# A change to a kernel

A Trainium2 kernel in raw Bass. Each change is traced through the code before it is run; then its result is given, and at the end why.

## The inputs

From the reference program:

~~~python
kernel_name = 'mk_seq_preln_d2_jaxref_r8_4a1d2a'
~~~

The reference program's inputs, by name, type and shape:

~~~text
L0_attn_hidden_states: float32 [2, 1024, 128]
L0_attn_Wq: float32 [128, 128]
L0_attn_bq: float32 [128]
L0_attn_Wk: float32 [128, 128]
L0_attn_bk: float32 [128]
L0_attn_Wv: float32 [128, 128]
L0_attn_bv: float32 [128]
L0_attn_rel_bias: float32 [32, 16]
L0_ffn_W_r: float32 [128, 128]
L0_ffn_W_k: float32 [128, 128]
L0_ffn_W_v: float32 [128, 128]
L0_ffn_mu_r: float32 [128]
L0_ffn_mu_k: float32 [128]
L1_attn_lmlg: float32 [128]
L1_attn_theta: float32 [128]
L1_attn_last_conv_init: float32 [128]
L1_attn_ln_w: float32 [128]
L1_attn_ln_b: float32 [128]
L1_attn_w1: float32 [128, 512]
L1_attn_b1: float32 [512]
L1_attn_w2: float32 [512, 128]
L1_attn_b2: float32 [128]
L1_ffn_gate_w: float32 [8, 128]
L1_ffn_w1: float32 [8, 352, 128]
L1_ffn_w3: float32 [8, 352, 128]
L1_ffn_w2: float32 [8, 128, 352]
~~~

## The kernel

This version passes the check below. Parts that the changes do not touch are left out, as marked.

~~~python
import concourse.bass as bass
from concourse import mybir
from concourse.alu_op_type import AluOpType as ALU
from contextlib import ExitStack
import numpy as np
F32 = mybir.dt.float32
F32R = mybir.dt.float32r
BF16 = mybir.dt.bfloat16
U32 = mybir.dt.uint32
ACT = mybir.ActivationFunctionType
AX = mybir.AxisListType
B, S, D = 2, 1024, 128
H = 16
DH = D // H
NB = 32
NBLK = S // 128
PAIRS = B * H // 2
BAND = 32
EPS = 1e-5
DIAG, EDGE, STEP, BASED = 0, 256, 416, 544
# ... lines 21 to 23 left out
ROW_STEP = 48
ROW_MAX = 51
# ... lines 26 to 31 stand in the diff
                  * np.float32(16)).astype(np.int32)
    return np.where(n < 16, n, np.minimum(large, NB - 1))
def bias_selectors():
    sel = np.zeros((NB, WCOLS), np.float32)
    for at, distances, base in ((DIAG, range(-127, 128), 0), (EDGE, range(1, 160), NB - 1), (STEP, [BAND] * 128, 0),
                                (BASED, range(-127, 128), NB - 1)):
# ... lines 38 to 41 left out
def step_rows():
    rows = np.zeros((14, 2 * S), np.float32)
# ... lines 44 to 48 left out
    rows[13, 160:176] = np.tile(np.arange(NBLK), 2)
    rows[13, 176:192] = np.tile(np.arange(NBLK), 2) + np.repeat(np.arange(2) - 64, NBLK)
    return rows
class Pair:
    def __init__(self, turn, r):
        self.turn, self.r = turn, r
        self.set = r % 3
        self.use = r // 3 + turn
# ... lines 57 to 61 left out
class Chain:
    def __init__(self, eng, sem, base=0):
        self.eng, self.sem, self.base, self.k = eng, sem, base, 0
    def mark(self, ins):
        self.k += 1
        return ins.then_inc(self.sem, 1)
    def settle(self):
        self.eng.wait_ge(self.sem, self.base + self.k)
AHEAD = 6
MAX_AT = 12
RING = 2 * 16 + 1
KB_BUFS = 4
# ... lines 74 to 79 stand in the diff
    if slot == 2 * MAX_AT:
        return None
    return divmod(slot - (1 if slot > 2 * MAX_AT else 0), 2)
def context_rows_out(sp, p, CT, CD, ctx_out):
    for a in range(2):
        for half in range(2):
            g = 32 * (2 * a + half)
            sp.dma_start(CD[bass.ds(p.n, 1), a, :, half * 512:half * 512 + 512].rearrange("o c t -> (o c) t"),
                         CT[g:g + VW, p.set, :]).then_inc(ctx_out[p.set], 16)
def context_in(sp, b, XT, XN, CD, ctx_in):
    at = b * (H * VW * S)
# ... lines 91 to 97 stand in the diff
    QD, KD = dram("q_parts", (B * D, 3, S), BF16), dram("k_parts", (B * D, 3, S), BF16)
    WD, WPD = dram("bias_vectors", (2 * H, WCOLS - EDGE)), dram("bias_parts", (2 * H, 3, NPARTS), BF16)
    SD = dram("step_rows", (2 * H, 5, S), BF16)
    MD = dram("row_maxima", (PAIRS, 2, 2, S), BF16)
    def sb(name, shape, dt=F32):
        return ctx.enter_context(nc.sbuf_tensor("sb_" + name, shape, dt))
    def pb(name, shape):
        return ctx.enter_context(nc.psum_tensor(name, shape, F32))
    def sem(name):
        return ctx.enter_context(nc.semaphore(name))
# ... lines 108 to 111 left out
    KRB = sb("key_rows_b", [5, 2 * S], BF16)
    DELTA = sb("far_bias", [128, 2 * H])
# ... lines 114 to 120 stand in the diff
    QO, KO = sb("q_operand", [128, 3, S], BF16), sb("k_operand", [128, 3, 2 * S], BF16)
    TT, TP = sb("bias_tables", [128, 3, 2, 160]), sb("bias_table_parts", [96, 3, 2, 192], BF16)
    VB = sb("v_operand", [128, 3, 2, NBLK, 32])
    P = sb("probs", [128, KB_BUFS, 2, S])
    KR, WR = P[0:5, 3, :, :].rearrange("r c t -> r (c t)"), P[0:2 * H, 2, 0, 0:BASED]
# ... lines 126 to 128 left out
    MR = sb("max_rows", [32, 128], BF16)
    PA = [pb(f"psA{n}", [128, 512]) for n in range(3)]
    PB = pb("psB", [128, 4 * 512])
    PV = pb("psV", [128, 512])
    names = ("w_in bias_in flip_in rows_in half_ready x_ve x_rstd xn_ready xt_psum xt_ready q_psum k_psum v_psum "
             "q_full k_full q_high k_high q_rest0 k_rest0 q_mid0 k_mid0 q_low0 k_low0 q_rest1 k_rest1 q_mid1 k_mid1 "
# ... lines 135 to 146 stand in the diff
    K_BANKS = (quarter(1), PA[0][:], quarter(1), quarter(0))
    V_BANKS = (quarter(2), PA[1][:], quarter(2), quarter(1))
    x_v = x.rearrange("b (n p) d -> p (b n) d", p=128)
    def load_keys(eng, p, heads=range(2)):
        for a in heads:
            at = p.n * (16 * 3 * S) + a * DH * 3 * S
# ... lines 153 to 158 left out
        do_pair(Pair(0, 0), first=True)
# ... lines 160 to 255 left out
        def do_pair(p, first=False, left=2):
# ... lines 257 to 279 left out
    def _(pool):
# ... lines 281 to 300 left out
        for c in (2, 3):
            for full, parts, high, rest, mid, low, out in ((QF, QP, "q_high", "q_rest1", "q_mid1", "q_low1", q_out),
# ... lines 303 to 306 left out
                pool.tensor_tensor(full, full, hi, ALU.subtract).then_inc(s[rest], 1)
                pool.wait_ge(s[rest], c - 1)
                pool.tensor_copy(mi, full).then_inc(s[mid], 1)
                pool.wait_ge(s[mid], c - 1)
                pool.tensor_tensor(lo, full, mi, ALU.subtract).then_inc(s[low], 1)
        pool.wait_ge(s["flip_in"], 32)
        pool.wait_ge(s["xn_ready"], 16)
        pool.tensor_tensor(X[:], X[:], BV[:].rearrange("p (o d) -> p o d", o=1).to_broadcast([128, 16, D]), ALU.add
                           ).then_inc(bv_added, 1)
# ... lines 316 to 326 stand in the diff
        for n in range(2):
            act.dma_start(REL[:, H * n:H * n + H], rel).then_inc(s["bias_in"], 16)
        act.dma_start(KR, rows_d[0:5, :]).then_inc(s["rows_in"], 16)
        act.wait_ge(s["rows_in"], 16)
        nc.scalar.copy(KRB[:], KR).then_inc(s["key_rows"], 1)
        act.wait_ge(s["w_psum"], 1)
        nc.scalar.copy(W[:, 0:512], PA[0][0:2 * H, :])
        nc.scalar.copy(W[:, 512:WCOLS], PA[1][0:2 * H, 0:WCOLS - 512]).then_inc(s["w_copied"], 1)
        nc.scalar.copy(DELTA[:], PA[2][:, 0:2 * H]).then_inc(s["far_ready"], 1)
        act.wait_ge(s["w_in"], 16 * 6)
        nc.scalar.activation(BQS[:], BQ[:], ACT.Identity, scale=DH ** -0.5).then_inc(s["bq_scaled"], 1)
# ... lines 338 to 369 left out
        def do_pair(p, first=False, left=2):
            for j in range(2 * NBLK):
                kb, a = j // 2, j % 2
                act.wait_ge(s["b_ready"], p.n * 16 + (j + 1))
# ... lines 374 to 381 left out
                ins.then_inc(s["exp_done"], 1)
                if j == 2 and not first:
# ... lines 384 to 390 stand in the diff
        pe.wait_ge(s["bias_in"], 16 * 3)
        for at, out in ((0, PA[0]), (512, PA[1])):
# ... lines 393 to 405 left out
        def project(c, what="qkv"):
# ... lines 407 to 421 left out
                nc.tensor.matmul(K_BANKS[c], WK[:], xt, start=True, stop=True).then_inc(s["k_psum"], 1)
# ... lines 423 to 437 left out
        def scores(turn, j, p, t, half, fresh=False):
# ... lines 439 to 471 left out
        def values(p, kb, piece):
            pe.wait_ge(s["exp_done"], p.n * 16 + (2 * kb + 2))
            at = 256 * piece
# ... lines 475 to 487 left out
        def max_transpose(turn, p, last=False):
            if not last:
                free_bank(turn, 2 * MAX_AT)
# ... lines 491 to 496 stand in the diff
        pe.wait_ge(s["flip_ready"], 4)
        pe.wait_ge(s["key_copies"], 32)
        pe.wait_ge(s["k_high"], 2)
        pe.wait_ge(s["v_read"], 2)
        for t in range(16 + AHEAD):
            turn, j = (Pair(0, -2), t + 16 - AHEAD) if t < AHEAD else (Pair(0, -1), t - AHEAD)
# ... lines 503 to 513 left out
        def do_pair(p, first=False, left=2):
            for j in range(2 * NBLK):
# ... lines 516 to 525 left out
                if not first:
                    for kb, piece in VALUES_AFTER.get(j, ()):
# ... lines 528 to 533 stand in the diff
                values(Pair(0, 15), kb, piece)
    @block.vector
    def _(dve):
        own = Chain(dve, s["own_v"])
# ... lines 538 to 602 left out
        def pair_max(p):
            dve.wait_ge(s["a_used"], p.n * 32 + 32)
            nc.vector.tensor_reduce(M[:], MX[:, p.set, :, :, :], AX.X, ALU.max).then_inc(s["m_step"], 1)
# ... lines 606 to 610 left out
            dve.wait_ge(s["m_step"], p.n * 2 + 2)
            nc.vector.scalar_tensor_tensor(MHL[:, 1, :, :], M[:], -1.0, MHL[:, 0, :, :],
                                           ALU.mult, ALU.subtract).then_inc(s["max_parts"], 1)
# ... lines 614 to 618 left out
        def do_pair(p, first=False, left=2):
            for j in range(2 * NBLK):
                q, t = next_tile(p, j, left)
                if q:
                    tile_max(q, t)
# ... lines 624 to 636 stand in the diff
      "turn3": 46, "xmt": 47, "logits": 48, "top": 49, "gap": 50, "gates": 51}
LAST = START[-1] + AT["gates"] + 3
TILES = 2 * SLOT_TILES
# ... lines 640 to 644 left out
def tail_weights(nc, ctx, w):
    def sb(name, shape, dt=F32):
        return ctx.enter_context(nc.sbuf_tensor("wt_" + name, shape, dt))
    t = {"r": sb("r", [D, D]), "k": sb("k", [D, D]), "v": sb("v", [D, D]),
         "mu": sb("mu", [D, 2]), "rows": sb("rows", [128, 6, D]), "ln": sb("ln", [D, 2]), "l1": sb("l1", [D, FF]),
         "b1": sb("b1", [128, 4]), "l2": sb("l2", [128, 4, D]), "gate": sb("gate", [D, NE]),
         "iota": sb("iota", [128, NE]), "tri": sb("tri", [128, 128]), "numbers": sb("numbers", [128, 192]), "lane": sb("lane", [128, 1]),
         "w1": sb("w1", [D, NE, HID]), "w3": sb("w3", [D, NE, HID]), "w2": sb("w2", [128, NE, 3, D])}
    loads = [(t["r"][:], w["W_r"]), (t["k"][:], w["W_k"]), (t["v"][:], w["W_v"]),
# ... lines 654 to 664 left out
    for n, name in enumerate(("lmlg", "theta", "init", "ln_w", "ln_b", "b2")):
        loads.append((t["rows"][:, n, :], w[name].partition_broadcast(128)))
# ... lines 667 to 678 stand in the diff
        return [ctx.enter_context(nc.semaphore(f"t_{name}{k}")) for k in range(n)]
    pos_ready, xm_out = sems("pos_ready", 2), sems("xm_out", CH)
    x_in, y_out = sems("x_in", RING_X), sems("y_out", RING_Y)
    y_in, stored = sems("y_in", 4), sems("stored", 2)
    ve_ready, rstd_ready, nb_ready = (sems(n, CH) for n in ("ve", "rstd", "nb"))
    XMD = [nc.dram_tensor(f"rows_x{h}", (S, D), F32, kind="Internal").ap() for h in range(2)]
# ... lines 685 to 693 stand in the diff
    XM = XN_ALL
    RS, ST = per_chunk("rs", [128, 64]), per_chunk("st", [128, 4, 6])
# ... lines 696 to 705 stand in the diff
    RW, EW = sb("rw", [128, 16]), sb("ew", [128, 16])
    E1, E2 = sb("e1", [128, 16, NE]), sb("e2", [128, 16, NE])
    E12 = sb("e12", [128, 2, HALF + 1, NE], BF16)
    TL, CUM, BASE, OH = (sb(n, [128, 2, NE]) for n in ("tl", "cum", "base", "one8"))
# ... lines 710 to 720 left out
    BANK = [ctx.enter_context(nc.psum_tensor(f"bank{n}", [128, 512], F32)) for n in range(8)]
    R0, R1 = BANK[0::2], BANK[1::2]
    U_PS, V_PS, HX_PS, Y_PS = BANK[0:4]
    RANK, WHO_PS = (R1[1], R1[3]), (R0[1], R0[3])
# ... lines 725 to 730 stand in the diff
        return tile[:].rearrange("p g d -> p (g d)")
# ... lines 732 to 738 stand in the diff
        n = slot - TILES_FROM - 2
# ... lines 740 to 743 left out
    def _(sp):
        context_rows_out(sp, Pair(0, 15), CT, CD, ctx_out)
        for n in range(3):
            sp.wait_ge(ctx_out[n], 64 + 64 * (6 - (n > 0)))
        context_in(sp, 1, XT, XN_ALL, CD, ctx_in)
        def rows_out(c):
            sp.wait_ge(s["xm"], c + 1)
# ... lines 751 to 760 left out
        def half_out(h):
            for n in range(4):
                i = HALF * h + 2 * n
                sp.wait_ge(s["weights"], CH + i // 2 + 1)
                sp.dma_start(out_v[:, i:i + 2, :], X[:, i:i + 2, :]).then_inc(stored[h], 16)
# ... lines 766 to 773 left out
    def _(pool):
        own = Chain(pool, s["own_p"])
        own.mark(pool.memset(MHALF[:], -0.5))
        own.mark(pool.memset(ONES[:], 1.0))
# ... lines 778 to 788 stand in the diff
        def gather(n):
# ... lines 790 to 798 left out
        def scatter(n):
            h, k = divmod(n, SLOT_TILES)
            pool.wait_ge(s["ys"], n + 1)
            pool.indirect_dma_start(YD[h], bass.IndirectOffsetOnAxis(PLACE[h][:, k:k + 1], 0), YS[:, n % RING_Y, :], None,
                                    bounds_check=2 * S - 1, oob_is_err=False).then_inc(y_out[n % RING_Y], 16)
        for slot in range(SLOTS):
            for c, k in chunks_at(slot):
                if k == AT["rstd1"]:
                    rstd(c, 0)
# ... lines 808 to 814 stand in the diff
                if k == AT["rstd4"]:
# ... lines 816 to 825 left out
                    gather(n + GATHERED)
# ... lines 827 to 838 stand in the diff
                                           bias=NB[c][:, w, g:g + 1])
            return ins
        def step(c, k):
            if k == AT["norm1"]:
# ... lines 843 to 866 stand in the diff
                nc.scalar.copy(flat(H2T[c]), R1[c][:]).then_inc(s["h2t"], 1)
# ... lines 868 to 881 stand in the diff
                nc.scalar.copy(flat(XMT[c]), R1[c][:]).then_inc(s["xmt"], 1)
            if k == AT["gap"]:
                act.wait_ge(s["gap"], c + 1)
                nc.scalar.activation(EX[c][:], DL[c][:], ACT.Tanh, scale=0.5).then_inc(s["gap_tanh"], 1)
# ... lines 886 to 891 left out
        def tile_turned(n):
            at = slice(0 if n >= 1 else 384, 512 if n + 2 < TILES else 384)
            if n <= TILES:
                act.wait_ge(s["hx_psum"], n + 3)
                nc.scalar.copy(HX[:, n % 3, at], HX_PS[:, at]).then_inc(s["hx"], 1)
        for slot in range(SLOTS):
# ... lines 898 to 901 left out
            for n in tile_at_slot(slot):
# ... lines 903 to 913 stand in the diff
            return ins
# ... lines 915 to 922 stand in the diff
                for g in GROUPS:
# ... lines 924 to 934 stand in the diff
                for g in GROUPS:
                    to, at = R1[c][:, 128 * g:128 * g + 128], slice(128 * g, 128 * g + 128)
                    nc.tensor.matmul(to, now[:, at], R1W[:], start=True, stop=False)
# ... lines 938 to 944 stand in the diff
            if k == AT["turn2"]:
                pe.wait_ge(s["xn4"], c + 1)
                transpose4(XN[c], R1[c]).then_inc(s["t4"], 1)
            if AT["up"] <= k < AT["up"] + 4:
# ... lines 949 to 955 stand in the diff
                                 ).then_inc(s["up_hid"], 1)
            if k == AT["down"]:
                pe.wait_ge(s["hid"], 4 * c + 4)
                for g in GROUPS:
                    to = R0[c][:, 128 * g:128 * g + 128]
# ... lines 961 to 964 left out
                ins.then_inc(s["l2_psum"], 1)
            if k == AT["turn3"]:
                pe.wait_ge(s["xm"], c + 1)
                transpose4(XM[:, 4 * c:4 * c + 4, :], R1[c]).then_inc(s["t5"], 1)
# ... lines 969 to 971 left out
                    ins = nc.tensor.matmul(R0[c][:, 8 * g:8 * g + 8], XMT[c][:, g, :], t["gate"][:], start=True, stop=True)
                ins.then_inc(s["logits"], 1)
        def ranks(h):
# ... lines 975 to 977 left out
            e, to = E12[:, h], RANK[h][:, 0:NE * (HALF + 1)]
# ... lines 979 to 1028 left out
        for slot in range(SLOTS):
# ... lines 1030 to 1038 left out
                tile_down(n)
    @block.vector
# ... lines 1041 to 1076 stand in the diff
                own.mark(V.bn_stats(ST[c][:, g, :], src[:, g, :]))
            own.settle()
            for g in GROUPS:
                own.mark(V.bn_aggr(MV[c][:, g, :], ST[c][:, g, :]))
            own.settle()
            ins = V.tensor_scalar(VE[c][:, 0, :], MV[c][:, :, 1], EPS, None, ALU.add)
            if second:
                own.mark(ins)
                ins = V.tensor_scalar(VE[c][:, 1, :], MV[c][:, :, 1], 1.0 + EPS, EPS * EPS, ALU.mult, ALU.add)
                own.settle()
            ins.then_inc(ve_ready[c], 1)
# ... lines 1088 to 1102 stand in the diff
                                         R0[c][:].rearrange("p (g h w) -> p g h w", g=4, w=DH),
                                         RS[c][:].rearrange("p (g h o) -> p g h o", g=4, o=1).to_broadcast([128, 4, H, DH]),
# ... lines 1105 to 1108 left out
            if k == AT["stats1"]:
                stats(c, X1[c])
# ... lines 1111 to 1118 stand in the diff
                own.settle()
            if k == AT["stats2"]:
                stats(c, X2[c], second=True)
# ... lines 1122 to 1141 stand in the diff
                stats(c, Y[c])
            if k == AT["norm4"]:
                shift(c, 2)
                own.mark(V.tensor_tensor(XY[c][:], X2[c][:], Y[c][:], ALU.add))
            if k == AT["x3"]:
                dve.wait_ge(s["l2_psum"], c + 1)
# ... lines 1148 to 1161 left out
                V.tensor_tensor(DL[c][:], M8[c][:, :, 1], M8[c][:, :, 0], ALU.subtract).then_inc(s["gap"], 1)
# ... lines 1163 to 1179 left out
                V.tensor_scalar(EW[:, 4 * c:4 * c + 4], EX[c][:], 0.5, 0.5, ALU.mult, ALU.add).then_inc(s["weights"], 1)
# ... lines 1181 to 1227 left out
            V.tensor_copy(TE[h][:], TEF[:]).then_inc(s["te"], 1)
# ... lines 1229 to 1268 left out
        for slot in range(SLOTS):
# ... lines 1270 to 1282 left out
def program(nc, a, out):
    ctx = ExitStack()
    with ctx:
        X = ctx.enter_context(nc.sbuf_tensor("x", [128, B * NBLK, D], F32))
        XT = ctx.enter_context(nc.sbuf_tensor("xn_T", [128, B * S], F32))
        XN = ctx.enter_context(nc.sbuf_tensor("xn", [128, 16, D], F32))
        CT = ctx.enter_context(nc.sbuf_tensor("context_T", [128, 3, 512], F32))
        ID = ctx.enter_context(nc.sbuf_tensor("sb_ident", [128, 128], F32))
        CD = nc.dram_tensor("context_rows", (PAIRS, 2, VW, S), F32, kind="Internal").ap()
# ... lines 1292 to 1308 stand in the diff
    from concourse import mybir as _mybir
    from concourse.bass_utils import run_bass_kernel_spmd as _run
# ... lines 1311 to 1332 left out
~~~

## The check

Each version is built for the chip and then run in the instruction-level simulator with its race detector on. The run must end, and the outputs must be finite and agree with the reference within bounds. A version can fail by a data race, a semaphore race, a deadlock, NaN or inf, wrong values, a read of memory that it has not written, or a refusal by the build. The simulator fills memory that was never written with NaN and refuses most reads of bytes that still belong to an earlier tile.

## Change 1, to the kernel above

~~~diff
--- before.py
+++ after.py
@@ -26,6 +26,7 @@
 ROWS = 53
 VW = DH + 1
 SLOT_TILES = 23
+ROUND = float(1.5 * 2 ** 23)
 def buckets(n):
     n = np.maximum(n, 0)
     large = 16 + (np.log(np.maximum(n, 1).astype(np.float32) / np.float32(16)) / np.float32(np.log(2.0))
@@ -74,6 +75,10 @@
 VALUES_AT = {4: ((0, 0),), 5: ((0, 1), (1, 0)), 6: ((1, 1),), 7: ((2, 0),), 8: ((2, 1),), 9: ((3, 0),), 10: ((3, 1),),
              11: ((4, 0),), 12: ((4, 1),), 13: ((5, 0),), 14: ((5, 1),), 15: ((6, 0),)}
 VALUES_AFTER = {0: ((6, 1),), 1: ((7, 0),), 2: ((7, 1),)}
+MIX_AT = {(14, 12): ("context", 0), (14, 13): ("context", 1), (15, 3): ("turn", 0), (15, 4): ("turn", 1),
+          (15, 5): ("keys", 0), (15, 6): ("gate", 0), (15, 7): ("keys", 1), (15, 8): ("values", 0), (15, 9): ("gate", 1),
+          (15, 11): ("values", 1)}
+GATE_AT = (7, 10)
 def ring_slot(j, half):
     return 2 * j + half + (1 if j >= MAX_AT else 0)
 def ring_use(slot):
@@ -91,7 +96,18 @@
     sp.dma_start(XT[:, b * S:b * S + S], bass.AP(CD.tensor, at, [[VW * S, H], [S, DH], [1, S]])).then_inc(ctx_in, 16)
     sp.dma_start(XN[0:H, NBLK * b:NBLK * b + NBLK, :].rearrange("h n d -> h (n d)"),
                  bass.AP(CD.tensor, at + DH * S, [[VW * S, H], [1, S]])).then_inc(ctx_in, 16)
-def attention_block(nc, ctx, io, X, XT, XN, CT, CD, ID, later_loads, loaded, bv_added, ctx_out, ctx_in):
+class Kept:
+    def __init__(self, nc, ctx):
+        def sb(name, shape):
+            return ctx.enter_context(nc.sbuf_tensor("kept_" + name, shape, F32))
+        self.ROWS = sb("rows", [128, 6, 512])
+        self.X2, self.A, self.HH = ([self.ROWS[:, n + c, :].rearrange("p (g d) -> p g d", d=D) for c in range(2)]
+                                    for n in (0, 2, 4))
+        self.R2W, self.K2W = sb("r_prev", [D, D]), sb("k_prev", [D, D])
+        self.MU1, self.B1 = sb("mu1", [128, 2]), sb("b1_sum", [128, 4])
+        self.CR, self.CI, self.CI2 = sb("cr", [128, D]), sb("ci", [128, D]), sb("ci2", [128, D])
+        self.W1, self.W2, self.W4, self.W5 = (sb(f"work{n}", [128, D]) for n in range(4))
+def attention_block(nc, ctx, io, X, XT, XN, CT, CD, ID, later_loads, loaded, bv_added, ctx_out, ctx_in, wt, kept):
     (x, Wq, bq, Wk, bk, Wv, bv, rel, ident_d, flip_d, sel_d, rows_d) = io
     def dram(name, shape, dt=F32):
         return nc.dram_tensor(name, shape, dt, kind="Internal").ap()
@@ -114,7 +130,8 @@
     W, WP = sb("bias_w", [2 * H, WCOLS]), sb("bias_w_parts", [2 * H, 3, BASED], BF16)
     STEPS = sb("steps", [2 * H, 5, S], BF16)
     VH = sb("v_by_pair", [128, PAIRS, NBLK, 16])
-    QP, KP = sb("q_split", [128, 2, 3, 512], BF16), sb("k_split", [128, 2, 3, 512], BF16)
+    QP, KP = (kept.ROWS[:, n:n + 3, :].rearrange("p a t -> p (a t)").bitcast(BF16)
+              .rearrange("p (c n t) -> p c n t", c=2, n=3) for n in (0, 3))
     QF, KF = sb("q_full", [128, 2, 512]), sb("k_full", [128, 2, 512])
     ST, MV = sb("ln_stats", [128, 16, 6]), sb("ln_mv", [128, 16, 2])
     VE, RSTD, MHALF = sb("ln_ve", [128, 16]), sb("ln_rstd", [128, 16]), sb("minus_half", [128, 16])
@@ -135,12 +152,26 @@
              "q_low1 k_low1 v_read w_psum w_copied far_ready w_high w_rest w_mid w_parts w_out wp_out "
              "key_rows key_copies steps_ready steps_out flip_ready vb_zero vb_ready a_ready a_used "
              "b_ready exp_done pv_done evac_done max_parts max_psum max_rows max_out max_in "
-             "bq_scaled m_step own_v flip_zero").split()
+             "bq_scaled m_step own_v flip_zero "
+             "m_ctx m_b1 m_sums m_x1 m_ve m_rstd m_xn m_turned m_xnt m_k m_r m_relu m_ka m_gate m_v m_ve2 m_rstd2 "
+             "m_weights m_gamma m_angle m_cosine").split()
     s = {n: sem(n) for n in names}
     x_in = [sem(f"x_in{n}") for n in range(4)]
     q_out, k_out = ([sem(f"{n}_out{c}") for c in range(4)] for n in "qk")
     ops_in = [sem(f"ops_in{n}") for n in range(3)]
     LOADS = 2 * (3 + 4 + 1) + 2 + 6
+    MXN = [sb(f"m_xn_{c}", [128, 4, D]) for c in range(2)]
+    X1 = [XT[:, S + 512 * m:S + 512 * m + 512].rearrange("p (g d) -> p g d", d=D) for m in range(2)]
+    XNT = [sb(f"m_xnt_{c}", [128, 513]) for c in range(2)]
+    RS, MST, MMV = sb("m_rs", [128, 2, 64]), sb("m_st", [128, 8, 6]), sb("m_mv", [128, 8, 2])
+    MVE, MRSTD = sb("m_ve", [128, 2, 2, 4]), sb("m_rstd", [128, 2, 2, 4])
+    R1W, K1W, L1W = wt["r"], wt["k"], wt["l1"]
+    TURNED, KEYS = (PA[1], PA[2]), (PA[0], PA[2])
+    GROUPS = range(4)
+    def quarter_of(bank):
+        return bank[:].rearrange("p (g d) -> p g d", g=4)
+    def keys_of(full, m):
+        return full[:, m, :].rearrange("p (g d) -> p g d", g=4)
     def quarter(n):
         return PB[:, 512 * n:512 * n + 512]
     Q_BANKS = (quarter(0), quarter(3), quarter(0), quarter(3))
@@ -316,11 +347,18 @@
         for dst, src in later_loads:
             pool.dma_start(dst, src).then_inc(loaded, 16)
         def do_pair(p, first=False, left=2):
-            if not first:
-                pool.wait_ge(s["b_ready"], p.n * 16)
             if left:
+                if not first:
+                    pool.wait_ge(s["b_ready"], p.n * 16)
                 values(p + 1)
         steady(pool, do_pair)
+        for m in range(2):
+            pool.wait_ge(s["m_ve"], m + 1)
+            pool.tensor_tensor(MRSTD[:, m, 0, :], MVE[:, m, 0, :], MHALF[:, 0:4], ALU.pow).then_inc(s["m_rstd"], 1)
+        for m in range(2):
+            pool.wait_ge(s["m_ve2"], m + 1)
+            pool.tensor_tensor(MRSTD[:, m, :, :], MVE[:, m, :, :], MHALF[:, 0:8].rearrange("p (w g) -> p w g", w=2),
+                               ALU.pow).then_inc(s["m_rstd2"], 1)
     @block.scalar
     def _(act):
         act.dma_start(SEL[:], sel_d).then_inc(s["bias_in"], 16)
@@ -384,7 +422,19 @@
                     evacuate(p + -1)
                 if j == MAX_AT - 1 and left:
                     max_copy(p + 1)
+                if p.n == 14 and j == 13:
+                    act.wait_ge(loaded, 16 * len(later_loads))
+                    nc.scalar.activation(kept.W1[:], wt["rows"][:, 0, :], ACT.Exp).then_inc(s["m_gamma"], 1)
+                    act.wait_ge(s["m_gamma"], 1)
+                    nc.scalar.activation(kept.W2[:], kept.W1[:], ACT.Exp, scale=-1.0).then_inc(s["m_gamma"], 1)
+                if p.n == 15 and j in GATE_AT:
+                    m = GATE_AT.index(j)
+                    act.wait_ge(s["m_r"], m + 1)
+                    nc.scalar.activation(MXN[m][:].rearrange("p g d -> p (g d)"), PA[1][:], ACT.Tanh, scale=0.5
+                                         ).then_inc(s["m_gate"], 1)
         steady(act, do_pair)
+        act.wait_ge(s["m_angle"], 1)
+        nc.scalar.activation(kept.W5[:], kept.W4[:], ACT.Sin, scale=float(2 * np.pi)).then_inc(s["m_cosine"], 1)
         evacuate(Pair(0, 15))
     @block.tensor
     def _(pe):
@@ -491,6 +541,50 @@
             pe.wait_ge(s["max_parts"], p.n + 1)
             nc.tensor.matmul(PA[2 * MAX_AT % 3][0:32, 0:128], MHL[:].rearrange("p a h t -> p (a h t)"), IDB[:],
                              start=True, stop=True).then_inc(s["max_psum"], 1)
+        def mix(what, m):
+            if what == "context":
+                if m == 0:
+                    pe.wait_ge(ctx_in, 32)
+                    pe.wait_ge(loaded, 16 * len(later_loads))
+                    for n in range(4):
+                        ins = nc.tensor.matmul(PA[1][:, 128 + n:129 + n], L1W[:, 128 * n:128 * n + 128], wt["ln"][:, 1:2],
+                                               start=True, stop=True)
+                    ins.then_inc(s["m_b1"], 1)
+                    for n in range(8):
+                        ins = nc.tensor.transpose(PA[1][:, 16 * n:16 * n + 16], XN[0:H, n, :], ID[0:H, 0:H])
+                    ins.then_inc(s["m_sums"], 1)
+                else:
+                    pe.wait_ge(s["max_rows"], 16)
+                for g in GROUPS:
+                    at = 512 * m + 128 * g
+                    ins = nc.tensor.transpose((PA[2], PA[0])[m][:, 128 * g:128 * g + 128], XT[:, at:at + 128], ID[:])
+                ins.then_inc(s["m_ctx"], 1)
+            if what == "turn":
+                pe.wait_ge(s["m_xn"], 4 * m + 4)
+                pe.wait_ge(s["m_x1"], 1)
+                pe.wait_ge(s["m_weights"], 6)
+                for g in GROUPS:
+                    ins = nc.tensor.transpose(TURNED[m][:, 128 * g:128 * g + 128], MXN[m][:, g, :], ID[:])
+                ins.then_inc(s["m_turned"], 1)
+            if what == "keys":
+                pe.wait_ge(s["m_xnt"], m + 1)
+                pe.wait_ge(s["m_x1"], 2)
+                nc.tensor.matmul(KEYS[m][:], K1W[:], XNT[m][:, 1:513], start=True, stop=False)
+                nc.tensor.matmul(KEYS[m][:], kept.K2W[:], XNT[m][:, 0:512], start=False, stop=True).then_inc(s["m_k"], 1)
+            if what == "gate":
+                if m:
+                    pe.wait_ge(s["m_gate"], m)
+                for g in GROUPS:
+                    to = PA[1][:, 128 * g:128 * g + 128]
+                    nc.tensor.matmul(to, XNT[m][:, 1 + 128 * g:129 + 128 * g], R1W[:], start=True, stop=False)
+                    ins = nc.tensor.matmul(to, XNT[m][:, 128 * g:128 * g + 128], kept.R2W[:], start=False, stop=True)
+                ins.then_inc(s["m_r"], 1)
+            if what == "values":
+                pe.wait_ge(s["m_ka"], m + 1)
+                for g in GROUPS:
+                    ins = nc.tensor.matmul(KEYS[m][:, 128 * g:128 * g + 128], keys_of(KF, m)[:, g, :], wt["v"][:],
+                                           start=True, stop=True)
+                ins.then_inc(s["m_v"], 1)
         for c in range(3):
             transposes(c)
             project(c)
@@ -528,6 +622,8 @@
                         values(p + -1, kb, piece)
                 for kb, piece in VALUES_AT.get(j, ()):
                     values(p, kb, piece)
+                if (p.n, j) in MIX_AT:
+                    mix(*MIX_AT[p.n, j])
         steady(pe, do_pair)
         for j in range(3):
             for kb, piece in VALUES_AFTER[j]:
@@ -624,13 +720,113 @@
                     if t == 15:
                         pair_max(q)
         steady(dve, do_pair)
+        V = nc.vector
+        dve.wait_ge(loaded, 16 * len(later_loads))
+        own.mark(V.tensor_scalar(kept.W4[:], wt["rows"][:, 1, :], float(0.5 / np.pi), 0.25, ALU.mult, ALU.add))
+        own.mark(V.tensor_scalar(kept.MU1[:], wt["mu"][:], -1.0, 1.0, ALU.mult, ALU.add))
+        own.mark(V.memset(XNT[0][:, 0:1], 0.0))
+        own.settle()
+        own.mark(V.tensor_scalar(kept.W5[:], kept.W4[:], ROUND, ROUND, ALU.add, ALU.subtract))
+        own.settle()
+        own.mark(V.tensor_tensor(kept.W5[:], kept.W4[:], kept.W5[:], ALU.subtract))
+        own.settle()
+        V.tensor_scalar(kept.W4[:], kept.W5[:], 0.4999999, -0.4999999, ALU.min, ALU.max).then_inc(s["m_angle"], 1)
+        for n, (now, prev) in enumerate(((R1W, kept.R2W), (K1W, kept.K2W))):
+            V.tensor_scalar(prev[:], now[:], kept.MU1[:, n:n + 1], None, ALU.mult).then_inc(s["m_weights"], 1)
+        dve.wait_ge(s["m_weights"], 2)
+        for n, now in enumerate((R1W, K1W)):
+            V.tensor_scalar(now[:], now[:], wt["mu"][:, n:n + 1], None, ALU.mult).then_inc(s["m_weights"], 1)
+        dve.wait_ge(s["m_b1"], 1)
+        V.tensor_scalar(L1W[:], L1W[:], wt["ln"][:, 0:1], None, ALU.mult).then_inc(s["m_weights"], 1)
+        dve.wait_ge(s["m_sums"], 1)
+        V.tensor_tensor(kept.B1[:], wt["b1"][:], PA[1][:, 128:132], ALU.add).then_inc(s["m_weights"], 1)
+        own.mark(V.reciprocal(RS[:].rearrange("p m h -> p (m h)"), PA[1][:, 0:128]))
+        own.settle()
+        dve.wait_ge(bv_added, 1)
+        def x1(m):
+            dve.wait_ge(s["m_ctx"], m + 1)
+            V.tensor_tensor(X1[m].rearrange("p g (h w) -> p g h w", w=DH),
+                            (PA[2], PA[0])[m][:].rearrange("p (g h w) -> p g h w", g=4, w=DH),
+                            RS[:, m, :].rearrange("p (g h o) -> p g h o", g=4, o=1).to_broadcast([128, 4, H, DH]),
+                            ALU.mult).then_inc(s["m_x1"], 1)
+            dve.wait_ge(s["m_x1"], m + 1)
+            own.mark(V.tensor_tensor(X1[m], X1[m], X[:, 4 * m:4 * m + 4, :], ALU.add))
+            own.settle()
+        def stats(m, src, second):
+            for g in GROUPS:
+                own.mark(V.bn_stats(MST[:, 4 * m + g, :], src[:, g, :]))
+            own.settle()
+            for g in GROUPS:
+                own.mark(V.bn_aggr(MMV[:, 4 * m + g, :], MST[:, 4 * m + g, :]))
+            own.settle()
+            var = MMV[:, 4 * m:4 * m + 4, 1]
+            ins = V.tensor_scalar(MVE[:, m, 0, :], var, EPS, None, ALU.add)
+            if second:
+                own.mark(ins)
+                ins = V.tensor_scalar(MVE[:, m, 1, :], var, 1.0 + EPS, EPS * EPS, ALU.mult, ALU.add)
+                own.settle()
+            ins.then_inc(s["m_ve2" if second else "m_ve"], 1)
+        def normed_group(m, src, dst, w):
+            for g in GROUPS:
+                yield V.tensor_scalar(dst[:, g, :], src[:, g, :], MMV[:, 4 * m + g, 0:1], MRSTD[:, m, w, g:g + 1],
+                                      ALU.subtract, ALU.mult)
+        for m in range(2):
+            x1(m)
+            stats(m, X1[m], False)
+        for m in range(2):
+            dve.wait_ge(s["m_rstd"], m + 1)
+            for ins in normed_group(m, X1[m], MXN[m], 0):
+                ins.then_inc(s["m_xn"], 1)
+        for m in range(2):
+            dve.wait_ge(s["m_turned"], m + 1)
+            V.tensor_copy(XNT[m][:, 1:513], TURNED[m][:]).then_inc(s["m_xnt"], 1)
+            if m == 0:
+                dve.wait_ge(s["m_xnt"], 1)
+                own.mark(V.tensor_copy(XNT[1][:, 0:1], XNT[0][:, 512:513]))
+                own.settle()
+        for m in range(2):
+            dve.wait_ge(s["m_k"], m + 1)
+            V.tensor_scalar(QF[:, m, :], KEYS[m][:], 0.0, None, ALU.max).then_inc(s["m_relu"], 1)
+            dve.wait_ge(s["m_relu"], m + 1)
+            V.tensor_tensor(KF[:, m, :], QF[:, m, :], QF[:, m, :], ALU.mult).then_inc(s["m_ka"], 1)
+        for m in range(2):
+            dve.wait_ge(s["m_gate"], m + 1)
+            dve.wait_ge(s["m_v"], m + 1)
+            own.mark(V.scalar_tensor_tensor(keys_of(QF, m), MXN[m][:], 1.0, quarter_of(KEYS[m]), ALU.add, ALU.mult))
+            own.settle()
+            own.mark(V.scalar_tensor_tensor(kept.X2[m], keys_of(QF, m), 0.5, X1[m], ALU.mult, ALU.add))
+            own.settle()
+            stats(m, kept.X2[m], True)
+        for m in range(2):
+            dve.wait_ge(s["m_rstd2"], m + 1)
+            for w, dst in ((1, kept.HH[m]), (0, kept.A[m])):
+                for ins in normed_group(m, kept.X2[m], dst, w):
+                    own.mark(ins)
+            own.settle()
+            for n, op in ((3, ALU.mult), (4, ALU.add)):
+                own.mark(V.tensor_tensor(kept.HH[m], kept.HH[m], wt["rows"][:, n, :].rearrange("p (o d) -> p o d", o=1)
+                                         .to_broadcast([128, 4, D]), op))
+                own.settle()
+        dve.wait_ge(s["m_gamma"], 2)
+        dve.wait_ge(s["m_cosine"], 1)
+        init = wt["rows"][:, 2, :]
+        own.mark(V.tensor_tensor(kept.CR[:], kept.W2[:], kept.W5[:], ALU.mult))
+        own.mark(V.tensor_tensor(kept.W1[:], kept.W2[:], kept.W2[:], ALU.mult))
+        own.mark(V.tensor_tensor(kept.W4[:], kept.W5[:], kept.W5[:], ALU.mult))
+        own.settle()
+        own.mark(V.tensor_tensor(kept.CI[:], kept.CR[:], init, ALU.mult))
+        own.mark(V.tensor_scalar(kept.W2[:], kept.W4[:], 2.0, -1.0, ALU.mult, ALU.add))
+        own.mark(V.tensor_tensor(kept.W5[:], kept.W1[:], init, ALU.mult))
+        own.settle()
+        own.mark(V.tensor_tensor(kept.CI2[:], kept.W5[:], kept.W2[:], ALU.mult))
+        own.settle()
 FF = 512
 NE, HID = 8, 352
 MROWS = (128, 128, 96)
 CH = 4
 HALF = NBLK
-ROUND = float(1.5 * 2 ** 23)
-START = (0, 3, 20, 23)
+START = (-22, -20, 0, 3)
+FIRST = (22, 22, 0, 0)
 AT = {"ctx": 0, "x1": 1, "stats1": 3, "rstd1": 5, "norm1": 6, "turn1": 8, "xnt": 9, "k_r": 10, "relu": 12, "v": 14,
       "x2": 15, "stats2": 17, "rstd2": 19, "norm2": 20, "spiral": 22, "prev": 24, "stats4": 26, "rstd4": 28,
       "norm4": 29, "turn2": 31, "h2t": 32, "up": 33, "down": 37, "x3": 40, "stats5": 41, "rstd5": 43, "norm5": 44,
@@ -667,12 +863,11 @@
     for m, rows in enumerate(MROWS):
         loads.append((t["w2"][0:rows, :, m, :], w["w2"][:, 128 * m:128 * m + rows, :].rearrange("e p d -> p e d")))
     return t, loads
-def tail_block(nc, ctx, t, n_loads, loaded, ident, X, XT, XN_ALL, CT, CD, bv_added, ctx_out, ctx_in, out):
+def tail_block(nc, ctx, t, kept, ident, X, XT, XN_ALL, CT, CD, ctx_out, ctx_in, out):
     def sb(name, shape, dt=F32):
         return ctx.enter_context(nc.sbuf_tensor("t_" + name, shape, dt))
-    names = ("own_v own_p sums xn1 t1 xnt k_psum r_psum relu ka gate_r v_psum h_norm a_norm hh prev "
-             "xn4 t4 h2t up_hid hid l2_psum xm t5 xmt logits gap gap_tanh weights mix_w l1_w b1_psum "
-             "b1_sum ones gamma angle cosine e12 ranks te "
+    names = ("own_v own_p sums xn1 t1 xnt k_psum r_psum relu ka gate_r v_psum h_norm a_norm prev "
+             "xn4 t4 h2t up_hid hid l2_psum xm t5 xmt logits gap gap_tanh weights ones e12 ranks te "
              "one_hots table hx_psum hx u_psum v_up silu hm y_psum ys own_a").split()
     s = {n: ctx.enter_context(nc.semaphore("t_" + n)) for n in names}
     def sems(name, n):
@@ -685,9 +880,12 @@
     YD = [nc.dram_tensor(f"rows_y{h}", (2 * S, D), F32, kind="Internal").ap() for h in range(2)]
     def per_chunk(name, shape):
         return [sb(f"{name}{c}", shape) for c in range(CH)]
-    X1, X2, XN, KR, KA, TH, A, HH, Y = (per_chunk(n, [128, 4, D]) for n in
-                                        ("x1", "x2", "xn", "kr", "ka", "th", "a", "hh", "y"))
-    XNT = per_chunk("xnt", [128, 513])
+    def second_batch(name, shape, first=(None, None)):
+        return list(first) + [sb(f"{name}{c}", shape) for c in (2, 3)]
+    XN, KR, KA, TH, Y = (per_chunk(n, [128, 4, D]) for n in ("xn", "kr", "ka", "th", "y"))
+    X1 = second_batch("x1", [128, 4, D])
+    X2, A, HH = (second_batch(n, [128, 4, D], first) for n, first in (("x2", kept.X2), ("a", kept.A), ("hh", kept.HH)))
+    XNT = second_batch("xnt", [128, 513])
     U, H2T, XMT, XY = KR, KR, KA, TH
     HIDT = [sb(f"hidt{n}", [128, 4, 512]) for n in range(2)]
     G = [sb(f"prev{n}", [128, 4, D]) for n in range(2)]
@@ -696,10 +894,8 @@
     MV, VE, RSTD, NB = (per_chunk(n, shape) for n, shape in (("mv", [128, 4, 2]), ("ve", [128, 2, 4]),
                                                              ("rstd", [128, 2, 4]), ("nb", [128, 2, 4])))
     MHALF, HOLD = sb("mhalf", [128, 8]), sb("hold", [128, 1])
-    R1W, R2W, K1W, K2W, L1W = t["r"], sb("r_prev", [D, D]), t["k"], sb("k_prev", [D, D]), t["l1"]
-    MU1, B1 = sb("mu1", [128, 2]), sb("b1_sum", [128, 4])
-    CR, CI, CI2 = sb("cr", [128, D]), sb("ci", [128, D]), sb("ci2", [128, D])
-    W1, W2, W4, W5 = (sb(f"work{n}", [128, D]) for n in range(4))
+    R1W, R2W, K1W, K2W, L1W, B1 = t["r"], kept.R2W, t["k"], kept.K2W, t["l1"], kept.B1
+    CR, CI, CI2 = kept.CR, kept.CI, kept.CI2
     TRI, ONES = sb("tri", [128, 128], BF16), sb("ones", [128, 128], BF16)
     LG, M8, I8 = per_chunk("lg", [128, 4, 8]), per_chunk("m8", [128, 4, 8]), [sb(f"i8{c}", [128, 4, 8], U32) for c in range(CH)]
     IF, DL, EX = per_chunk("if", [128, 4, 2]), per_chunk("dl", [128, 4]), per_chunk("ex", [128, 4])
@@ -725,6 +921,7 @@
     LMLG, THETA, INIT, LNW, LNB, B2 = (t["rows"][:, n, :] for n in range(6))
     GROUPS = range(4)
     COMBINE = SLOT_TILES + 8
+    MIXED = (2, 2, 0, 0)
     def wide(row):
         return row.rearrange("p (o d) -> p o d", o=1).to_broadcast([128, 4, D])
     def flat(tile):
@@ -732,7 +929,7 @@
     def quarter(bank):
         return bank[:].rearrange("p (g d) -> p g d", g=4)
     def chunks_at(slot):
-        return [(c, slot - START[c]) for c in range(CH) if START[c] <= slot <= START[c] + AT["gates"]]
+        return [(c, slot - START[c]) for c in range(CH) if START[c] + FIRST[c] <= slot <= START[c] + AT["gates"]]
     def half_at(slot, after):
         return [h for h in range(2) if slot == START[2 * h + 1] + AT["gates"] + (after, 1 + 2 * after)[h]]
     def tile_at_slot(slot):
@@ -778,11 +975,10 @@
         own.mark(pool.memset(E12[:, :, HALF:HALF + 1, :], 0.0))
         own.mark(pool.memset(OH[:], 1.0))
         own.mark(pool.memset(HM[:, :, HID:384], 0.0))
-        pool.wait_ge(loaded, 16 * n_loads)
         own.settle()
         pool.tensor_copy(TRI[:], t["tri"][:]).then_inc(s["ones"], 1)
         def rstd(c, n):
-            pool.wait_ge(ve_ready[c], n + 1)
+            pool.wait_ge(ve_ready[c], n + 1 - MIXED[c])
             w = 2 if n == 1 else 1
             pool.tensor_tensor(RSTD[c][:, 0:w, :], VE[c][:, 0:w, :], MHALF[:, 0:4 * w].rearrange("p (w g) -> p w g", w=w),
                                ALU.pow).then_inc(rstd_ready[c], 1)
@@ -808,7 +1004,6 @@
                 if k == AT["rstd2"]:
                     rstd(c, 1)
                 if k == AT["prev"] and c < 2:
-                    pool.wait_ge(s["hh"], c + 1)
                     own.mark(pool.tensor_tensor(G[c][:], HH[c][:], wide(CR[:]), ALU.mult))
                     own.settle()
                     pool.tensor_tensor(G[c][:], G[c][:], wide(CI2[:]), ALU.add).then_inc(s["prev"], 1)
@@ -827,12 +1022,6 @@
     @block.scalar
     def _(act):
         own = Chain(act, s["own_a"])
-        act.wait_ge(loaded, 16 * n_loads)
-        nc.scalar.activation(W1[:], LMLG, ACT.Exp).then_inc(s["gamma"], 1)
-        act.wait_ge(s["gamma"], 1)
-        nc.scalar.activation(W2[:], W1[:], ACT.Exp, scale=-1.0).then_inc(s["gamma"], 1)
-        act.wait_ge(s["angle"], 1)
-        nc.scalar.activation(W5[:], W4[:], ACT.Sin, scale=float(2 * np.pi)).then_inc(s["cosine"], 1)
         def normed(c, n, src, dst, w=0):
             for g in GROUPS:
                 ins = nc.scalar.activation(dst[:, g, :], src[:, g, :], ACT.Identity, scale=RSTD[c][:, w, g:g + 1],
@@ -843,24 +1032,24 @@
                 act.wait_ge(nb_ready[c], 1)
                 normed(c, 0, X1[c], XN[c]).then_inc(s["xn1"], 1)
             if k == AT["xnt"]:
-                act.wait_ge(s["t1"], c + 1)
+                act.wait_ge(s["t1"], c - 1)
                 if c % 2:
-                    act.wait_ge(s["xnt"], c)
+                    act.wait_ge(s["xnt"], c - 2)
                     own.mark(nc.scalar.copy(XNT[c][:, 0:1], XNT[c - 1][:, 512:513]))
                 nc.scalar.copy(XNT[c][:, 1:513], R0[c][:]).then_inc(s["xnt"], 1)
             if k == AT["relu"]:
-                act.wait_ge(s["k_psum"], c + 1)
+                act.wait_ge(s["k_psum"], c - 1)
                 nc.scalar.activation(flat(KR[c]), R0[c][:], ACT.Relu).then_inc(s["relu"], 1)
-                act.wait_ge(s["r_psum"], c + 1)
+                act.wait_ge(s["r_psum"], c - 1)
                 nc.scalar.activation(flat(TH[c]), R1[c][:], ACT.Tanh, scale=0.5).then_inc(s["gate_r"], 1)
-                act.wait_ge(s["relu"], c + 1)
+                act.wait_ge(s["relu"], c - 1)
                 nc.scalar.activation(flat(KA[c]), flat(KR[c]), ACT.Square).then_inc(s["ka"], 1)
             if k == AT["norm2"]:
                 act.wait_ge(nb_ready[c], 2)
                 normed(c, 1, X2[c], HH[c], w=1).then_inc(s["h_norm"], 1)
                 normed(c, 1, X2[c], A[c]).then_inc(s["a_norm"], 1)
             if k == AT["norm4"]:
-                act.wait_ge(nb_ready[c], 3)
+                act.wait_ge(nb_ready[c], 3 - MIXED[c])
                 normed(c, 2, Y[c], XN[c]).then_inc(s["xn4"], 1)
             if k == AT["h2t"]:
                 act.wait_ge(s["t4"], c + 1)
@@ -868,14 +1057,12 @@
             if AT["up"] <= k < AT["up"] + 4:
                 m = k - AT["up"]
                 act.wait_ge(s["up_hid"], 4 * c + m + 1)
-                if m == 0:
-                    act.wait_ge(s["b1_sum"], 1)
-                    if c >= 2:
-                        act.wait_ge(s["l2_psum"], c - 1)
+                if m == 0 and c >= 2:
+                    act.wait_ge(s["l2_psum"], c - 1)
                 nc.scalar.activation(HIDT[c % 2][:, m, :], (R0, R1)[m % 2][c][:], ACT.Silu, bias=B1[:, m:m + 1]
                                      ).then_inc(s["hid"], 1)
             if k == AT["norm5"]:
-                act.wait_ge(nb_ready[c], 4)
+                act.wait_ge(nb_ready[c], 4 - MIXED[c])
                 normed(c, 3, X[:, 4 * c:4 * c + 4, :], XM[:, 4 * c:4 * c + 4, :]).then_inc(s["xm"], 1)
             if k == AT["xmt"]:
                 act.wait_ge(s["t5"], c + 1)
@@ -903,11 +1090,6 @@
                 tile_turned(n)
     @block.tensor
     def _(pe):
-        pe.wait_ge(loaded, 16 * n_loads)
-        for m in range(4):
-            ins = nc.tensor.matmul(BANK[7][:, m:m + 1], t["l1"][:, 128 * m:128 * m + 128], t["ln"][:, 1:2],
-                                   start=True, stop=True)
-        ins.then_inc(s["b1_psum"], 1)
         def transpose4(src, dst):
             for g in GROUPS:
                 ins = nc.tensor.transpose(dst[:, 128 * g:128 * g + 128], src[:, g, :], ident[:])
@@ -915,8 +1097,6 @@
         def step(c, k):
             if k == AT["ctx"]:
                 pe.wait_ge(ctx_in, 32 * (c // 2) + 32)
-                if c == 3:
-                    pe.wait_ge(s["b1_sum"], 1)
                 for g in GROUPS:
                     at = 512 * c + 128 * g
                     nc.tensor.transpose(R0[c][:, 128 * g:128 * g + 128], XT[:, at:at + 128], ident[:])
@@ -924,11 +1104,10 @@
                     ins = nc.tensor.transpose(R1[c][:, 16 * g:16 * g + 16], XN_ALL[0:H, 4 * c + g, :], ident[0:H, 0:H])
                 ins.then_inc(s["sums"], 1)
             if k == AT["turn1"]:
-                pe.wait_ge(s["xn1"], c + 1)
+                pe.wait_ge(s["xn1"], c - 1)
                 transpose4(XN[c], R0[c]).then_inc(s["t1"], 1)
             if k == AT["k_r"]:
-                pe.wait_ge(s["xnt"], c + 1)
-                pe.wait_ge(s["mix_w"], 2)
+                pe.wait_ge(s["xnt"], c - 1)
                 prev, now = XNT[c][:, 0:512], XNT[c][:, 1:513]
                 nc.tensor.matmul(R0[c][:], K1W[:], now, start=True, stop=False)
                 nc.tensor.matmul(R0[c][:], K2W[:], prev, start=False, stop=True).then_inc(s["k_psum"], 1)
@@ -938,7 +1117,7 @@
                     ins = nc.tensor.matmul(to, prev[:, at], R2W[:], start=False, stop=True)
                 ins.then_inc(s["r_psum"], 1)
             if k == AT["v"]:
-                pe.wait_ge(s["ka"], c + 1)
+                pe.wait_ge(s["ka"], c - 1)
                 for g in GROUPS:
                     ins = nc.tensor.matmul(R0[c][:, 128 * g:128 * g + 128], KA[c][:, g, :], t["v"][:], start=True, stop=True)
                 ins.then_inc(s["v_psum"], 1)
@@ -949,7 +1128,6 @@
                 m = k - AT["up"]
                 if m == 0:
                     pe.wait_ge(s["h2t"], c + 1)
-                    pe.wait_ge(s["l1_w"], 1)
                 if m >= 2:
                     pe.wait_ge(s["hid"], 4 * c + m - 1)
                 nc.tensor.matmul((R0, R1)[m % 2][c][:], L1W[:, 128 * m:128 * m + 128], flat(H2T[c]), start=True, stop=True
@@ -1041,36 +1219,7 @@
     def _(dve):
         V = nc.vector
         own = Chain(dve, s["own_v"])
-        dve.wait_ge(loaded, 16 * n_loads)
-        own.mark(V.tensor_scalar(W4[:], THETA, float(0.5 / np.pi), 0.25, ALU.mult, ALU.add))
-        own.mark(V.tensor_scalar(MU1[:], t["mu"][:], -1.0, 1.0, ALU.mult, ALU.add))
-        for c in (0, 2):
-            own.mark(V.memset(XNT[c][:, 0:1], 0.0))
-        own.settle()
-        own.mark(V.tensor_scalar(W5[:], W4[:], ROUND, ROUND, ALU.add, ALU.subtract))
-        own.settle()
-        own.mark(V.tensor_tensor(W5[:], W4[:], W5[:], ALU.subtract))
-        own.settle()
-        V.tensor_scalar(W4[:], W5[:], 0.4999999, -0.4999999, ALU.min, ALU.max).then_inc(s["angle"], 1)
-        for n, (now, prev) in enumerate(((R1W, R2W), (K1W, K2W))):
-            own.mark(V.tensor_scalar(prev[:], now[:], MU1[:, n:n + 1], None, ALU.mult))
-        own.settle()
-        for n, now in enumerate((R1W, K1W)):
-            V.tensor_scalar(now[:], now[:], t["mu"][:, n:n + 1], None, ALU.mult).then_inc(s["mix_w"], 1)
-        dve.wait_ge(s["b1_psum"], 1)
-        V.tensor_scalar(L1W[:], L1W[:], t["ln"][:, 0:1], None, ALU.mult).then_inc(s["l1_w"], 1)
-        V.tensor_tensor(B1[:], t["b1"][:], BANK[7][:, 0:4], ALU.add).then_inc(s["b1_sum"], 1)
-        dve.wait_ge(s["gamma"], 2)
-        dve.wait_ge(s["cosine"], 1)
-        own.mark(V.tensor_tensor(CR[:], W2[:], W5[:], ALU.mult))
-        own.mark(V.tensor_tensor(W1[:], W2[:], W2[:], ALU.mult))
-        own.mark(V.tensor_tensor(W4[:], W5[:], W5[:], ALU.mult))
-        own.settle()
-        own.mark(V.tensor_tensor(CI[:], CR[:], INIT, ALU.mult))
-        own.mark(V.tensor_scalar(W2[:], W4[:], 2.0, -1.0, ALU.mult, ALU.add))
-        own.mark(V.tensor_tensor(W5[:], W1[:], INIT, ALU.mult))
-        own.settle()
-        own.mark(V.tensor_tensor(CI2[:], W5[:], W2[:], ALU.mult))
+        own.mark(V.memset(XNT[2][:, 0:1], 0.0))
         own.settle()
         def stats(c, src, second=False):
             for g in GROUPS:
@@ -1088,15 +1237,13 @@
         def shift(c, n):
             w = 2 if n == 1 else 1
             mean = MV[c][:, :, 0:1].rearrange("p g o -> p o g").to_broadcast([128, w, 4])
-            dve.wait_ge(rstd_ready[c], n + 1)
+            dve.wait_ge(rstd_ready[c], n + 1 - MIXED[c])
             V.scalar_tensor_tensor(NB[c][:, 0:w, :], mean, -1.0, RSTD[c][:, 0:w, :], ALU.mult, ALU.mult
                                    ).then_inc(nb_ready[c], 1)
         def step(c, k):
             x3 = X[:, 4 * c:4 * c + 4, :]
             if k == AT["x1"]:
-                dve.wait_ge(s["sums"], c + 1)
-                if c == 0:
-                    dve.wait_ge(bv_added, 1)
+                dve.wait_ge(s["sums"], c - 1)
                 own.mark(V.reciprocal(RS[c][:], R1[c][:, 0:64]))
                 own.settle()
                 own.mark(V.tensor_tensor(X1[c][:].rearrange("p g (h w) -> p g h w", w=DH),
@@ -1111,8 +1258,8 @@
             if k == AT["norm1"]:
                 shift(c, 0)
             if k == AT["x2"]:
-                dve.wait_ge(s["gate_r"], c + 1)
-                dve.wait_ge(s["v_psum"], c + 1)
+                dve.wait_ge(s["gate_r"], c - 1)
+                dve.wait_ge(s["v_psum"], c - 1)
                 own.mark(V.scalar_tensor_tensor(U[c][:], TH[c][:], 1.0, quarter(R0[c]), ALU.add, ALU.mult))
                 own.settle()
                 own.mark(V.scalar_tensor_tensor(X2[c][:], U[c][:], 0.5, X1[c][:], ALU.mult, ALU.add))
@@ -1122,20 +1269,21 @@
             if k == AT["norm2"]:
                 shift(c, 1)
             if k == AT["spiral"]:
-                dve.wait_ge(s["h_norm"], c + 1)
-                own.mark(V.tensor_tensor(HH[c][:], HH[c][:], wide(LNW), ALU.mult))
-                own.settle()
-                V.tensor_tensor(HH[c][:], HH[c][:], wide(LNB), ALU.add).then_inc(s["hh"], 1)
-                dve.wait_ge(s["hh"], c + 1)
                 if c < 2:
                     own.mark(V.tensor_tensor(U[c][:], HH[c][:], wide(CI[:]), ALU.add))
                 else:
+                    dve.wait_ge(s["h_norm"], c - 1)
+                    own.mark(V.tensor_tensor(HH[c][:], HH[c][:], wide(LNW), ALU.mult))
+                    own.settle()
+                    own.mark(V.tensor_tensor(HH[c][:], HH[c][:], wide(LNB), ALU.add))
+                    own.settle()
                     dve.wait_ge(s["prev"], c - 1)
                     own.mark(V.tensor_tensor(U[c][:], HH[c][:], G[c - 2][:], ALU.add))
                 own.settle()
                 own.mark(V.tensor_tensor(Y[c][:], U[c][:], HH[c][:], ALU.mult))
                 own.settle()
-                dve.wait_ge(s["a_norm"], c + 1)
+                if c >= 2:
+                    dve.wait_ge(s["a_norm"], c - 1)
                 own.mark(V.tensor_tensor(Y[c][:], Y[c][:], A[c][:], ALU.add))
                 own.settle()
             if k == AT["stats4"]:
@@ -1292,17 +1440,17 @@
         loaded, bv_added, ctx_in = (ctx.enter_context(nc.semaphore(n)) for n in ("loaded", "bv_added", "ctx_in"))
         ctx_out = [ctx.enter_context(nc.semaphore(f"ctx_out{n}")) for n in range(3)]
         weights, loads = tail_weights(nc, ctx, a)
+        kept = Kept(nc, ctx)
         with ExitStack() as attn:
             attention_block(nc, attn, [a[n] for n in ("x", "Wq", "bq", "Wk", "bk", "Wv", "bv", "rel", "ident",
                                                       "flip", "sel", "rows")], X, XT, XN, CT, CD, ID, loads, loaded,
-                            bv_added, ctx_out, ctx_in)
+                            bv_added, ctx_out, ctx_in, weights, kept)
         with nc.Block() as again:
             @again.gpsimd
             def _(pool):
                 pool.sem_clear(range(ctx_out[2].num + 1, 256))
         with ExitStack() as tail:
-            tail_block(nc, tail, weights, len(loads), loaded, ID, X, XT, XN, CT, CD, bv_added,
-                       ctx_out, ctx_in, out)
+            tail_block(nc, tail, weights, kept, ID, X, XT, XN, CT, CD, ctx_out, ctx_in, out)
 def kernel(**inputs):
     import numpy as _np
     import concourse.bacc as _bacc
~~~

### Trace

1. Inventory, in diff order.
- `ROUND` moves to the top. `MIX_AT` and `GATE_AT` place batch 0 mixing in pairs 14 and 15.
- `Kept` adds `ROWS` [128,6,512], two previous-weight tiles, `MU1`, `B1`, and seven [128,128] tiles. `QP`/`KP` become bf16 views of `ROWS`.
- There are 21 new semaphores, plus `MXN`, `XNT` and small tiles. `X1` sits in `XT[:, S:]`.
- Pool skips its `b_ready` wait when `left` is 0, and gains four `pow` instructions.
- ACT gains two Exp, two Tanh and one Sin. PE gains `mix` on `PA[0..2]`. DVE gains a long tail after `steady`.
- Tail block: `START`, `FIRST`, `MIXED`, counts changed to `c - 1`, and setup with its waits removed.
- `program` passes `weights` and `kept`.

2. Space. Kept is 12288+1024+24+3584 = 16920 B. `x`, `xn_T`, `xn`, `context_T` and ident total 31232; the weights are about 44900. Attention tiles: `KRB` 4096, `DELTA` 128, `SEL` and `W` about 6400, `WP` 3264, `STEPS` 10240, `VH` 8192, `QF`+`KF` 8192, LN tiles about 700, `QO` 6144, `KO` 12288, `TT` 3840, `TP` 2304, `VB` 6144, `P` 32768, `MR` 256, new tiles about 9100. The sum is near 207100 B against about 212,800 usable. Left-out lines hold the projection weights and a few small tiles, so the total cannot be finished. About 5.7 KB remains for them, a real but modest risk. The tail block shrinks.

3. View sizes. `ROWS[:, 0:3]` is 1536 fp32, hence 3072 bf16 = 2·3·512, which matches. Are the q/k parts read out before `kept.X2` is written? The operands of pairs 8 to 15 come from the DRAM copies of those parts. The printed mix follows scores that use those operands, though the `q_out` waits themselves are left out.

4. PE, pair 14, j=12: `mix("context",0)` writes PA[1] and PA[2] with no `a_used` wait. Can DVE still be reading a score tile there? With AHEAD=6, pair 15's tiles 6..15 go out in pair 14 at j=0..9. `max_transpose` of pair 15 belongs at ring slot 24, before j=12's slots, and waits `max_parts >= 16`. `pair_max` waits `a_used` to 15·32+32 before producing that value, so every tile read has completed. Context 1 writes PA[0] and waits `max_rows` 16, ACT's copy of the transpose.

5. Bank reuse afterwards.
- turn 0 writes PA[1]. Its readers were the B1 add (sixth `m_weights`) and the reciprocal, settled before x1(0). The waits `m_weights>=6` and `m_x1>=1` cover both.
- turn 1 writes PA[2], read by x1(0): `m_x1>=1`.
- keys 0 writes PA[0], read by x1(1): `m_x1>=2`.
- gate 0 writes PA[1], read by the XNT[0] copy: `m_xnt>=1` was waited in keys 0.
- keys 1 writes PA[2], after `m_xnt>=2`.
- values 0 and 1 overwrite PA[0] and PA[2] after `m_ka`, which follows `m_relu`.
- gate 1 overwrites PA[1] after `m_gate>=1`.

6. Accumulation. Each gate group does start then stop on one 128-column region before the next begins, so clearing a bank's bits never cuts an open group. The key pair does the same over 512 columns.

7. Does PE wait on ACT in a circle? PE (15,6) issues gate 0; ACT at j=7 waits `m_r>=1`; PE (15,9) waits `m_gate>=1`; ACT at j=10 waits `m_r>=2`. ACT's j=7 needs `b_ready` for tile 7, which PE reaches by its own j=7. DVE enters mixing after `steady` and needs nothing from late pair 15 except these PE mixes. Pool no longer waits in pair 15 and serves `m_ve` 1, 2, then `m_ve2` 1, 2. The Sin waits only on `m_angle`, made early by DVE. No cycle appears.

8. Could `ctx_in >= 32` at (14,12) hang? The SP lines issuing batch 0's `context_in` are left out. Only pairs 0 to 7 are needed; if SP issued it after pair 14's evacuation there would be a cycle. The printed code does not show that.

9. DVE data. `XNT[0]` column 0 is set and settled; `XNT[1]` column 0 comes from `XNT[0][:,512]` after `m_xnt>=1`, settled before the second copy. PE needs `m_xnt>=2` for XNT[1]. Tanh overwrites `MXN[m]` after `m_r`, hence after its transpose. `QF` is rewritten after `m_v`, past its square. `MVE` is rewritten after `m_rstd`. `stats(second)` attaches `m_ve2` to the later of two DVE instructions, whose queue the PSUM page of the Trainium skill calls strict FIFO, and the settle between only delays what follows.

10. Operands. `B1` and x1 each have one PSUM tensor input, as does the gate product; the PSUM page of the Trainium skill allows at most one. Pool touches only SBUF.

11. Constants. W1 and W2 are made by ACT under `m_gamma` 1, 2; W5 by Sin after `m_angle`. DVE reuses W1, W4 and W5 after `m_gamma>=2` and `m_cosine>=1`. `R1W`/`K1W` are scaled after `m_weights>=2`, when the previous copies have read them. `L1W` is scaled after `m_b1`, so the raw product is used for `B1`. LN rows 3 and 4 are ln_w and ln_b.

12. Tail slots. c=0: START -22, first slot 0, k=22 (spiral). c=1: first slot 2, k=22. c=2 at slot 0, c=3 at slot 3. `xn4` order: slots 7, 9, 29, 32, so `c + 1` counts hold. `sums`, `t1`, `xnt`, `k_psum`, `relu`, `ka`, `gate_r`, `v_psum` and `h_norm` now count only c=2, 3, matching `c - 1`; c=3 waits `xnt>=1`. Every access to `X1`/`XNT` entries 0 and 1 (None) has k<22 and is skipped.

13. `MIXED`. For c<2 only stats4 and stats5 run: `ve_ready` 1 and 2, waits 3-2 and 4-2. The same holds for `rstd_ready` and `nb_ready`. `prev`: Pool slots 2 and 4, needed at slots 22 and 25, against counts 1 and 2. Kept HH is only read.

14. Removed waits. `loaded` was completed in attention by PE, ACT and DVE before the block ended. BANK[7] no longer carries b1, so its c=3 guard goes with it. `sem_clear` starts after `ctx_out[2]`; `ctx_in` is allocated earlier and keeps 32, so `ctx_in>=64` still works. `context_in(1)` overwrites the old X1 in a later block, after its last use. `XM` rows of c=0, 1 do not meet the batch 1 sums in rows 8 to 15.

15. `p.n == 14` and `(p.n, j) in MIX_AT` need plain integers in the last pairs. `Pair`'s definition of `n` and the body of `steady` are left out, so this stays open as a build risk.

16. Weighing. No printed line gives a failure. The remaining risks are the space margin, SP's hidden placement of `context_in`, and `p.n` in the loop. The riskiest new access is context 0 writing PA[1]/PA[2], closed by `pe.wait_ge(s["max_parts"], p.n + 1)`. The forecast is a pass.

Verdict before the run: it passes the check (chance of passing: 77 in 100).

### Result

The version failed with a data race.

~~~text
RaceCondition: Single-core race (core 0)
READ(t_hidt0) without proper synchronization with prior op WRITE(t_hidt0) which is Activation instruction #583, but this READ is only synchronized with Activation instructions through #582.
Prior Instruction I-8685 : ACT Activation wait:S[t_up_hid]>=4 out=[dt.float32@t_hidt0_set+1536:[[2048, 128], [1, 512]]] in=[dt.float32@bank1_set:[[512, 128], [1, 512]], dt.float32@kept_b1_sum_set+3:[[4, 128], [1, 1]], 1, 0] func=ActivationFunctionType.Silu  update:S[t_hid]++1
Current Instruction I-9100 :  PE Matmult out=[dt.float32@bank0_set:[[512, 128], [1, 128]]] in=[dt.float32@wt_l2_set+384:[[512, 128], [1, 128]], dt.float32@t_hidt0_set+1536:[[2048, 128], [1, 128]]] start_tensor_calc=False stop_tensor_calc=True tile_size=(128, 128) tile_position=(0, 0) 
~~~

## Trying a fix

The message names a PE matmul of `down` that reads `t_hidt0` at offset 1536, the m = 3 quarter of chunk 0. Its prior write is Activation #583, the Silu with `wait:S[t_up_hid]>=4`; the PE is synchronized only through #582. The changed `START = (-22, -20, 0, 3)` puts chunk 0's `up` in slots 11 to 14 and chunk 1's in 13 to 16. The Silus therefore run c0m0, c0m1, c0m2, c1m0, c0m3, so `hid` reaches 4 at c1m0, while `down` takes 4 as chunk 0 finished. The former gap of three slots kept all four in front. `up_hid` has the same interleaving: c0m3 is matmul 5 but waits for 4, covered only because c1m0 waited for 5 earlier. One repair is to use counts that belong to one chunk. Separate semaphores mend both counters and keep the new schedule.

~~~diff
--- before.py
+++ after.py
@@ -876,4 +876,5 @@
     x_in, y_out = sems("x_in", RING_X), sems("y_out", RING_Y)
     y_in, stored = sems("y_in", 4), sems("stored", 2)
+    up_done, hid_done = sems("up_c", CH), sems("hid_c", CH)
     ve_ready, rstd_ready, nb_ready = (sems(n, CH) for n in ("ve", "rstd", "nb"))
     XMD = [nc.dram_tensor(f"rows_x{h}", (S, D), F32, kind="Internal").ap() for h in range(2)]
@@ -1057,9 +1058,9 @@
             if AT["up"] <= k < AT["up"] + 4:
                 m = k - AT["up"]
-                act.wait_ge(s["up_hid"], 4 * c + m + 1)
+                act.wait_ge(up_done[c], m + 1)
                 if m == 0 and c >= 2:
                     act.wait_ge(s["l2_psum"], c - 1)
                 nc.scalar.activation(HIDT[c % 2][:, m, :], (R0, R1)[m % 2][c][:], ACT.Silu, bias=B1[:, m:m + 1]
-                                     ).then_inc(s["hid"], 1)
+                                     ).then_inc(hid_done[c], 1)
             if k == AT["norm5"]:
                 act.wait_ge(nb_ready[c], 4 - MIXED[c])
@@ -1130,9 +1131,9 @@
                     pe.wait_ge(s["h2t"], c + 1)
                 if m >= 2:
-                    pe.wait_ge(s["hid"], 4 * c + m - 1)
+                    pe.wait_ge(hid_done[c], m - 1)
                 nc.tensor.matmul((R0, R1)[m % 2][c][:], L1W[:, 128 * m:128 * m + 128], flat(H2T[c]), start=True, stop=True
-                                 ).then_inc(s["up_hid"], 1)
+                                 ).then_inc(up_done[c], 1)
             if k == AT["down"]:
-                pe.wait_ge(s["hid"], 4 * c + 4)
+                pe.wait_ge(hid_done[c], 4)
                 for g in GROUPS:
                     to = R0[c][:, 128 * g:128 * g + 128]
~~~

Each chunk now counts its own four `up` matmuls and four Silus, so `down` starts only after its m = 3 quarter is written, however chunks interleave. Bank reuse at m = 2 and 3 waits for the Silu two quarters back. Eight semaphores are added, as many as the change removed from the tail's names. No new circular wait arises. The remaining risk is a second fault later in the tail, where the shifted first half meets left-out tile code. Chance of passing: 82 in 100.

The patched version passed the check.

The run confirms that counts kept per chunk remove the race; the patched version was not run on a chip. The patch cures the fault: `down` now waits for chunk 0's own fourth Silu, and the offset of two slots stays. No run tested the `up_hid` half alone. It gives up no printed overlap and costs eight semaphores; the names `hid` and `up_hid` stay allocated with no printed use and could be dropped.

## Why change 1 failed

The rule comes from the code: a wait of `4 * c + 4` on a shared counter presumes that all four increments of chunk c precede any of chunk c+1. The kernel before the change had starts 0 and 3, the gap of three that chunks 2 and 3 still have. A chip would be exposed too: the architecture page of the Trainium skill has engines running independently except for semaphores, so `down` may read what its m = 3 quarter held before the Silu wrote it.

The trace in hindsight. Step 12 failed. It listed the new first slots, then concluded "so `c + 1` counts hold" from `xn4`, a stage with one increment per chunk. The counters with four increments per chunk, `hid` and `up_hid`, were not visited; step 16's "No printed line gives a failure" is therefore false. Writing out slots 11 to 15 in `chunks_at` order would have set the increments against the printed `4 * c + 4`. The slot loops of ACT and PE are left out, so this order is taken from the printed `chunks_at` and Pool's loop; the message agrees with it, since the wait for four covers only Activation #582 and c0 m3 is #583.

Step 7 is also wrong to say that DVE needs nothing from late pair 15 except the PE mixes: it waits for `m_gate` as well, from ACT's two Tanh at j = 7 and 10. That wait closes no cycle and has no part in this failure.

The shifted `up_hid` count is covered in the failing version and causes no deadlock. PE can reach the 5 that ACT's c1 m0 waits for, since c0 m3 on PE waits only for `hid` 2. The unprotected wait is the one before `down`.

To carry over. When a change alters the offsets between staggered chunks sharing one counting semaphore, list the increments in issue order for every stage that spans several slots (here four `up` steps against an offset of two) and check each `4 * c + ...` wait against that list, together with the waits that the same engine has already passed, which can cover it.
